# A change to a kernel

A Trainium2 kernel in raw Bass. Each change is traced through the code before it is run; then its result is given, and at the end why.

## The inputs

From the reference program:

~~~python
kernel_name = 'mk_cond_resid_d2_seqx_r2_b13ec0'
~~~

The reference program's inputs, by name, type and shape:

~~~text
x: float32 [8, 1024, 512]
cond_512: float32 [8, 256]
L0_cond_weight: float32 [512, 512]
L0_cond_bias: float32 [512]
L0_cond_affine_w: float32 [512, 256]
L0_cond_affine_b: float32 [512]
L1_cond_k_aff_w: float32 [512, 256]
L1_cond_k_aff_b: float32 [512]
L1_cond_k_w: float32 [512, 512]
L1_cond_k_b: float32 [512]
L1_cond_o_aff_w: float32 [512, 256]
L1_cond_o_aff_b: float32 [512]
L1_cond_o_w: float32 [512, 512]
L1_cond_o_b: float32 [512]
~~~

## The kernel

This version passes the check below. Lines that stand in the diff are not repeated here, as marked.

~~~python
from contextlib import ExitStack
import concourse.bass as bass
from concourse import mybir
F32 = mybir.dt.float32
F32R = mybir.dt.float32r
ALU = mybir.AluOpType
ACT = mybir.ActivationFunctionType
AX_X = mybir.AxisListType.X
P = 128
HEADS = 16
EPS = 1e-8
CLAMP = 256.0
DMA = 16
def build(nc, xT, condT, wT, affT, aff_b, lin_b, block_ones, token_mask, head_diag, dim_eye, outT):
    F, NT = xT.shape
    SD, B = condT.shape
    HD = F // HEADS
    KB = F // P
    SB = SD // P
    HR = P // HD
    T = 256
    N = NT // T
    PER_BATCH = NT // B // T
    TB = T // HR
    TG = P // HEADS
    NG = T // TG
    GJ = NG // HR
    NC = HEADS + HD
    SU = NG // GJ
    PB = 512 // P
    NPB = GJ // PB
    W = TB // HR
    DEPTH = 4
    NX1 = DEPTH + 1
    NLB = 3
    GAIN = (float(SD) ** -0.5, 1.0, 1.0)
    SCALE = float(HD) ** -0.5
    L0, K, O = range(3)
    assert HR == 4 and TG == 8 and GJ * NC <= 512 and NG * HEADS == 512 and W == 2 * GJ
    xT_v = xT.rearrange("(k p) t -> p k t", p=P)
    outT_v = outT.rearrange("(k p) t -> p k t", p=P)
    with ExitStack() as ctx:
        def sb(name, shape, dt=F32):
            return ctx.enter_context(nc.sbuf_tensor(name, [P] + shape, dt))
        def ps(name, shape):
            return ctx.enter_context(nc.psum_tensor(name, [P] + shape, F32))
        def sem(name):
            return ctx.enter_context(nc.semaphore(name))
        w_hi = [sb(f"w_hi{l}", [KB, F], F32R) for l in range(3)]
        w_lo = [sb(f"w_lo{l}", [KB, F], F32R) for l in range(3)]
        style = [sb(f"style{l}", [KB, B]) for l in range(3)]
        style_sq = [sb(f"style_sq{l}", [KB, B]) for l in range(3)]
        demod = [sb(f"demod{l}", [KB, B]) for l in range(3)]
        norm = [sb(f"norm{l}", [KB, B]) for l in range(3)]
        affb_sb = [sb(f"affb{l}", [KB]) for l in range(3)]
        bias_sb = [sb(f"bias{l}", [KB]) for l in range(3)]
        cond_sb = sb("cond", [SB, B])
        ones_f = sb("ones_f", [P])
        ones_r = sb("ones_r", [P], F32R)
        tok_mask = sb("tok_mask", [TG])
        diag = sb("diag", [HEADS])
        eye = sb("eye", [HD])
        x_sb = sb("x", [2, KB, T])
        x1_sb = sb("x1", [NX1, KB, T])
        x_hi, x_lo = sb("x_hi", [KB, T], F32R), sb("x_lo", [KB, T], F32R)
        x1_hi, x1_lo = sb("x1_hi", [KB, T], F32R), sb("x1_lo", [KB, T], F32R)
        kx_sb = sb("kx", [2, KB, T])
        k_rhs = sb("k_rhs", [NC, TB])
        k_bd = sb("k_bd", [HR * HEADS, TB])
        sv_sb = sb("sv", [2, NG, NC])
        mx = sb("mx", [NG])
        mx_hi, mx_lo = sb("mx_hi", [NG], F32R), sb("mx_lo", [NG], F32R)
        md_hi, md_lo = sb("md_hi", [NG, HEADS], F32R), sb("md_lo", [NG, HEADS], F32R)
        ex = sb("ex", [NG, HEADS])
        ex_hi, ex_lo = sb("ex_hi", [NG, HEADS], F32R), sb("ex_lo", [NG, HEADS], F32R)
        rcp = sb("rcp", [NG, HEADS])
        err = sb("err", [NG, HEADS])
        prob = sb("prob", [NG, HEADS])
        p_bd = sb("p_bd", [NG, TG, HEADS])
        y_sb = sb("y", [HEADS, HR, W])
        yr_sb = sb("yr", [KB, T])
        y_hi, y_lo = sb("y_hi", [2, KB, T], F32R), sb("y_lo", [2, KB, T], F32R)
        o_sb = sb("o", [2, KB, T])
        def halves(t, a, b, n=2):
            names = [f"d{d}" for d in range(len(t.shape) - 1)]
            flat = t.rearrange(f"p {' '.join(names)} -> p ({' '.join(names)})")
            return [flat[:, h * a * b:(h + 1) * a * b].rearrange("p (a b) -> p a b", a=a) for h in range(n)]
        aff_v = [halves(t, SB, F, 1)[0] for t in (o_sb[:, 0], y_sb[:, :, :, :], yr_sb[:, :, :])]
        w_raw = halves(p_bd[:, :, :, :], KB, F) + halves(sv_sb[:, :, :, :], KB, F, 1)
        w_sq = halves(k_bd[:, :, :], KB, F, 1) + halves(x1_sb[:, 1:NX1], KB, F)
        lin_ps = ps("lin_ps", [NLB, 512])
# ... lines 92 to 98 stand in the diff
        st_o = [sem(f"st_o{i}") for i in range(2)]
# ... lines 100 to 140 stand in the diff
            def load_x(c):
                if c >= 2:
                    sp.wait_ge(v_x1, 2 * (c - 1))
                sp.dma_start(x_sb[:, c % 2], xT_v[:, :, c * T:(c + 1) * T]).then_inc(ld_x[c % 2], DMA)
# ... lines 145 to 183 stand in the diff
        @block.tensor
        def _(pe):
            operands = {L0: (x_hi, x_lo), K: (x1_hi, x1_lo)}
# ... lines 187 to 204 stand in the diff
            def styles(l):
                pe.wait_ge(ld_first, DMA * FIRST)
                if l:
                    pe.wait_ge(ld_small, DMA * SMALL)
                    pe.wait_ge(v_style, l)
                for m in range(KB):
                    for s in range(SB):
                        mm = pe.matmul(y_ps[:, 0, (l * KB + m) * B:(l * KB + m + 1) * B],
                                       aff_v[l][:, s, m * P:(m + 1) * P], cond_sb[:, s, :],
                                       start=(s == 0), stop=(s == SB - 1))
                mm.then_inc(pe_style, 1)
# ... lines 216 to 222 stand in the diff
                for m in range(KB):
                    for k in range(KB):
                        mm = pe.matmul(y_ps[:, 1, (l * KB + m) * B:(l * KB + m + 1) * B],
# ... lines 226 to 244 stand in the diff
                    mm = pe.matmul(cd_ps[:, :], ones_r[:, :], r[:, :, :].rearrange("p g h -> p (g h)"),
                                   start=(r is hi), stop=(r is lo))
# ... lines 247 to 252 stand in the diff
                    if q % PB == 0 and c:
                        pe.wait_ge(a_y, NPB * (c - 1) + q // PB + 1)
                    for j in range(HR):
                        grp = j * GJ + q
                        mm = pe.matmul(y_ps[HD * j:HD * (j + 1), q // PB, (q % PB) * P:(q % PB + 1) * P],
                                       sv_sb[:, c % 2, grp, HEADS:NC],
# ... lines 259 to 285 stand in the diff
                act.wait_ge(pe_lin, done(l, c, m))
                b = c // PER_BATCH
                src = lin_ps[:, block_no[(l, c, m)] % NLB, 0:T]
                if l == O:
                    src = src.rearrange("p (j b w) -> p j b w", j=HR, b=HR)
                act.activation(out, src, ACT.Identity, bias=bias_sb[l][:, m:m + 1],
                               scale=demod[l][:, m, b:b + 1]).then_inc(a_lin, 1)
            def hi_part(l, c, h, out, src, raised):
                b = c // PER_BATCH
                for k in range(h * KB // 2, (h + 1) * KB // 2):
                    a = act.activation(out[:, k], src[:, k], ACT.Copy, scale=style[l][:, k, b:b + 1])
                a.then_inc(raised, 1)
            def x_hi_of(c, h):
                act.wait_ge(ld_x[c % 2], DMA * (c // 2 + 1))
# ... lines 300 to 336 stand in the diff
            def guess_reciprocal(c):
                act.wait_ge(pe_d, c + 1)
                act.activation(rcp[:], cd_ps[:, :].rearrange("p (g h) -> p g h", h=HEADS), ACT.Ln).then_inc(a_ln, 1)
                act.wait_ge(a_ln, c + 1)
                act.activation(rcp[:], rcp[:], ACT.Exp, scale=-1.0).then_inc(a_rcp, 1)
            def x1_hi_of(c, h):
                if c and h == 0:
                    act.wait_ge(pe_lin, done(K, c - 1, KB - 1))
                act.wait_ge(v_x1, 2 * c + h + 1)
# ... lines 346 to 351 stand in the diff
            def evacuate_scores(c, j):
# ... lines 353 to 359 stand in the diff
                               s_ps[:, j % 2, 0:GJ * NC].rearrange("p (g n) -> p g n", n=NC),
                               ACT.Copy).then_inc(a_sv, 1)
# ... lines 362 to 367 stand in the diff
                               ACT.Copy).then_inc(a_y, 1)
# ... lines 369 to 413 stand in the diff
                b = c // PER_BATCH
                dve.wait_ge(made, 2 * c + h + 1)
                for k in range(h * KB // 2, (h + 1) * KB // 2):
                    v = dve.scalar_tensor_tensor(out=out[:, k], in0=src[:, k], scalar=style[l][:, k, b:b + 1],
                                                 in1=hi[:, k], op0=ALU.mult, op1=ALU.subtract)
                v.then_inc(raised, 1)
            def x_lo_of(c, h):
                lo_part(L0, c, h, x_lo, x_sb[:, c % 2], x_hi, a_xhi, v_xlo)
            def x1_lo_of(c, h):
                lo_part(K, c, h, x1_lo, x1_sb[:, c % NX1], x1_hi, a_x1hi, v_x1lo)
            def y_lo_of(c, h):
                lo_part(O, c, h, y_lo[:, c % 2], yr_sb, y_hi[:, c % 2], a_yhi, v_ylo)
            def style_of(l):
                dve.wait_ge(pe_style, l + 1)
                dve.scalar_tensor_tensor(
                    out=style[l][:], in0=y_ps[:, 0, l * KB * B:(l + 1) * KB * B].rearrange("p (k b) -> p k b", b=B),
                    scalar=GAIN[l], in1=affb_sb[l][:].unsqueeze(2).to_broadcast([P, KB, B]),
# ... lines 431 to 470 stand in the diff
                dve.tensor_scalar(x1h, x1h, CLAMP, -CLAMP, ALU.min, ALU.max).then_inc(v_clip, 1)
                dve.wait_ge(v_clip, 2 * c + h + 1)
                dve.tensor_tensor(x1h, x1h, x_sb[:, c % 2, h * half:(h + 1) * half], ALU.add).then_inc(v_x1, 1)
            def maxima(c):
                dve.wait_ge(a_sv, SU * (c + 1))
                dve.tensor_reduce(out=mx[:], in_=sv_sb[:, c % 2, :, 0:HEADS], axis=AX_X,
                                  op=ALU.max).then_inc(v_max, 1)
                dve.wait_ge(v_max, c + 1)
                dve.tensor_copy(mx_hi[:], mx[:]).then_inc(v_mhi, 1)
                dve.wait_ge(v_mhi, c + 1)
                dve.tensor_tensor(mx_lo[:], mx[:], mx_hi[:], ALU.subtract).then_inc(v_mlo, 1)
                dve.wait_ge(v_mlo, c + 1)
                for src, dst in ((mx_hi, md_hi), (mx_lo, md_lo)):
                    v = dve.tensor_tensor(dst[:], src[:].unsqueeze(2).to_broadcast([P, NG, HEADS]),
                                          diag[:].unsqueeze(1).to_broadcast([P, NG, HEADS]), ALU.mult)
                v.then_inc(v_diag, 1)
            def finish(c, h):
                oh = o_sb[:, c % 2, h * half:(h + 1) * half]
                dve.wait_ge(a_lin, done(O, c, (h + 1) * half - 1))
                dve.tensor_tensor(oh, oh, x1_sb[:, c % NX1, h * half:(h + 1) * half], ALU.add).then_inc(v_out, 1)
            half = KB // 2
            def refine_reciprocal(c):
                dve.wait_ge(a_rcp, c + 1)
                dve.tensor_tensor(err[:], rcp[:], cd_ps[:, :].rearrange("p (g h) -> p g h", h=HEADS),
                                  ALU.mult).then_inc(v_err, 1)
                dve.wait_ge(v_err, c + 1)
                dve.scalar_tensor_tensor(out=rcp[:], in0=err[:], scalar=2.0, in1=rcp[:],
                                         op0=ALU.subtract, op1=ALU.mult).then_inc(v_rcp, 1)
                dve.wait_ge(v_rcp, c + 1)
                dve.scalar_tensor_tensor(out=prob[:], in0=rcp[:], scalar=-1.0, in1=ex[:],
                                         op0=ALU.mult, op1=ALU.mult).then_inc(v_prob, 1)
# ... lines 502 to 508 stand in the diff
                dve.wait_ge(pe_c, c + 1)
                dve.tensor_tensor(ex[:], sv_sb[:, c % 2, :, 0:HEADS],
                                  cd_ps[:, :].rearrange("p (g h) -> p g h", h=HEADS),
                                  ALU.subtract).then_inc(v_sub, 1)
            def split_exponentials(c):
                dve.wait_ge(a_exp, c + 1)
                dve.tensor_copy(ex_hi[:], ex[:]).then_inc(v_ehi, 1)
                dve.wait_ge(v_ehi, c + 1)
# ... lines 517 to 542 stand in the diff
           ("L1_cond_o_w", "L1_cond_o_aff_w", "L1_cond_o_aff_b", "L1_cond_o_b"))
def kernel(**inputs):
    import numpy as np
    import concourse.bacc as bacc
    from concourse.bass_utils import run_bass_kernel_spmd
    x = np.asarray(inputs["x"])
    B, L, F = x.shape
    part = np.arange(P)
    cols = lambda v: np.ascontiguousarray(np.asarray(v).reshape(F // P, P).T)
    turned = lambda a: np.ascontiguousarray(np.asarray(a).T)
    arrays = {"xT": turned(x.reshape(B * L, F)), "condT": turned(inputs["cond_512"])}
    for l, (w, aw, ab, b) in enumerate(_LAYERS):
        arrays[f"wT{l}"], arrays[f"affT{l}"] = turned(inputs[w]), turned(inputs[aw])
        arrays[f"aff_b{l}"], arrays[f"lin_b{l}"] = cols(inputs[ab]), cols(inputs[b])
    HD = F // HEADS
    arrays["block_ones"] = (part[:, None] // HEADS == part[None, :] // HEADS).astype(np.float32)
    arrays["token_mask"] = (part[:, None] // HEADS == np.arange(P // HEADS)[None, :]).astype(np.float32)
    arrays["head_diag"] = (part[:, None] % HEADS == np.arange(HEADS)[None, :]).astype(np.float32)
    arrays["dim_eye"] = (part[:, None] % HD == np.arange(HD)[None, :]).astype(np.float32)
    nc = bacc.Bacc("TRN2", target_bir_lowering=False, num_devices=1)
    d = {n: nc.dram_tensor(n, a.shape, mybir.dt.from_np(a.dtype), kind="ExternalInput").ap() for n, a in arrays.items()}
    outT = nc.dram_tensor("outT", (F, B * L), F32, kind="ExternalOutput").ap()
    three = lambda n: [d[f"{n}{l}"] for l in range(3)]
    build(nc, d["xT"], d["condT"], three("wT"), three("affT"), three("aff_b"), three("lin_b"),
          d["block_ones"], d["token_mask"], d["head_diag"], d["dim_eye"], outT)
    r = run_bass_kernel_spmd(nc, [arrays], core_ids=[0])
    return np.ascontiguousarray(r.results[0]["outT"].T).reshape(B, L, F)
~~~

## The check

Each version is built for the chip and then run in the instruction-level simulator with its race detector on. The run must end, and the outputs must be finite and agree with the reference within bounds. A version can fail by a data race, a semaphore race, a deadlock, NaN or inf, wrong values, a read of memory that it has not written, or a refusal by the build. The simulator fills memory that was never written with NaN and refuses most reads of bytes that still belong to an earlier tile.

## Change 1, to the kernel above

~~~diff
--- before.py
+++ after.py
@@ -92,7 +92,7 @@
         s_ps = ps("s_ps", [2, 512])
         cd_ps = ps("cd_ps", [512])
         y_ps = ps("y_ps", [NPB, 512])
-        ld_const = [sem(f"ld_const{l}") for l in range(3)]
+        ld_w = [[sem(f"ld_w{l}_{h}") for h in range(2)] for l in range(3)]
         ld_first, ld_small = sem("ld_first"), sem("ld_small")
         ld_x = [sem(f"ld_x{i}") for i in range(2)]
         ld_kbd = sem("ld_kbd")
@@ -100,41 +100,67 @@
         g_zero = sem("g_zero")
         v_eye = sem("v_eye")
         pe_style, v_style = sem("pe_style"), sem("v_style")
-        v_ssq, v_wsq, g_wsq = sem("v_ssq"), sem("v_wsq"), sem("g_wsq")
+        v_ssq, a_wsq, g_wsq = sem("v_ssq"), sem("a_wsq"), sem("g_wsq")
         pe_norm, v_norm, a_norm, v_demod = sem("pe_norm"), sem("v_norm"), sem("a_norm"), sem("v_demod")
         a_whi, v_wlo, a_ones = sem("a_whi"), sem("v_wlo"), sem("a_ones")
         pe_lin, a_lin = sem("pe_lin"), sem("a_lin")
         a_xhi, v_xlo = sem("a_xhi"), sem("v_xlo")
         v_clip, v_x1 = sem("v_clip"), sem("v_x1")
         a_x1hi, v_x1lo = sem("a_x1hi"), sem("v_x1lo")
-        a_krhs = sem("a_krhs")
+        a_krhs, v_krhs = sem("a_krhs"), sem("v_krhs")
         pe_s, a_sv = sem("pe_s"), sem("a_sv")
         v_max, v_mhi, v_mlo, v_diag = sem("v_max"), sem("v_mhi"), sem("v_mlo"), sem("v_diag")
         pe_c, v_sub, a_exp = sem("pe_c"), sem("v_sub"), sem("a_exp")
         v_ehi, v_elo, pe_d = sem("v_ehi"), sem("v_elo"), sem("pe_d")
         a_ln, a_rcp, v_err, v_rcp = sem("a_ln"), sem("a_rcp"), sem("v_err"), sem("v_rcp")
-        v_prob, v_pbd = sem("v_prob"), sem("v_pbd")
-        pe_pv, a_y, v_yr = sem("pe_pv"), sem("a_y"), sem("v_yr")
+        v_prob, v_pbd, a_pbd = sem("v_prob"), sem("v_pbd"), sem("a_pbd")
+        pe_pv, a_y, v_yr, a_yr = sem("pe_pv"), sem("a_y"), sem("v_yr"), sem("a_yr")
         a_yhi, v_ylo = sem("a_yhi"), sem("v_ylo")
         v_out = sem("v_out")
+        def blocks(l, c, ms=range(KB)):
+            return [("lin", l, c, m) for m in ms] if c >= 0 else []
+        def score_units(c, js=range(SU)):
+            return [("scores", c, j) for j in js] if c >= 0 else []
+        def one(step, c):
+            return [(step, c)] if c >= 0 else []
         def pe_steps(i):
-            def blocks(l, c):
-                return [("lin", l, c, m) for m in range(KB)] if 0 <= c < N else []
-            def one(step, c):
-                return [(step, c)] if 0 <= c < N else []
-            l0, k, h = blocks(L0, i), blocks(K, i), KB // 2
-            o = blocks(O, i - 4)
-            return (l0[:h] + one("max", i - 2) + l0[h:] + [("setup", K)] * (i == 0) + [("setup", O)] * (i == 1)
-                    + o[:1] + one("sum", i - 2) + o[1:] + k
-                    + one("scores", i - 1) + one("pv", i - 2))
+            if i == 0:
+                return (blocks(L0, 0, [0]) + [("norms", L0)] + blocks(L0, 0, [1, 2]) + [("styles", K)]
+                        + blocks(L0, 0, [3]) + [("norms", K), ("styles", O)] + blocks(K, 0))
+            if i == 1:
+                return blocks(L0, 1) + [("norms", O)] + blocks(K, 1) + score_units(0)
+            if i < DEPTH:
+                return (blocks(L0, i, [0, 1]) + one("max", i - 2) + blocks(L0, i, [2, 3]) + one("sum", i - 2)
+                        + score_units(i - 1) + blocks(K, i) + one("pv", i - 2))
+            return (blocks(L0, i, [0, 1]) + one("max", i - 2) + blocks(L0, i, [2, 3]) + blocks(O, i - 4, [0, 1])
+                    + one("sum", i - 2) + blocks(O, i - 4, [2, 3]) + blocks(K, i) + score_units(i - 1)
+                    + one("pv", i - 2))
+        last = N - 1
+        SHARED_Y, SHARED_P = N - 3, N - 2
+        pe_program = one("styles", L0) + [step for i in range(N) for step in pe_steps(i)]
+        pe_program += (
+            blocks(O, last - 3, [0]) + one("max", last - 1) + blocks(O, last - 3, [1])
+            + score_units(last, [0, 1]) + one("sum", last - 1) + score_units(last, [2, 3])
+            + blocks(O, last - 3, [2, 3]) + one("max", last) + one("pv", last - 1)
+            + blocks(O, last - 2, [0]) + one("sum", last) + blocks(O, last - 2, [1, 2, 3])
+            + blocks(O, last - 1, [0]) + one("pv", last) + blocks(O, last - 1, [1, 2, 3]) + blocks(O, last))
         block_no = {}
-        ITER = N + DEPTH
-        for i in range(ITER):
-            for step in pe_steps(i):
-                if step[0] == "lin":
-                    block_no[step[1:]] = len(block_no)
+        for step in pe_program:
+            if step[0] == "lin":
+                block_no[step[1:]] = len(block_no)
         def done(l, c, m):
             return block_no[(l, c, m)] + 1
+        def heads_to_partitions(copy, j):
+            y_v = y_sb[:, :, :, :].rearrange("p h b w -> p h (b w)")
+            for hr in range(HR):
+                inst = copy(yr_sb[HD * hr:HD * (hr + 1), :, j * TB:(j + 1) * TB], y_v[HD * j:HD * (j + 1), hr::HR, :])
+            return inst
+        def kx_to_block(copy, c, part):
+            tb, h = part // 2, part % 2
+            for hr in range(h * HR // 2, (h + 1) * HR // 2):
+                inst = copy(k_rhs[HD * tb:HD * (tb + 1), hr:HEADS:HR, :],
+                            kx_sb[HD * hr:HD * (hr + 1), c % 2, :, tb * TB:(tb + 1) * TB])
+            return inst
         block = ctx.enter_context(nc.Block())
         @block.sync
         def _(sp):
@@ -145,39 +171,60 @@
             def load_affine(l, landed):
                 sp.dma_start(aff_v[l], affT[l].rearrange("(s p) f -> p s f", p=P)).then_inc(landed, DMA)
                 sp.dma_start(affb_sb[l][:], aff_b[l]).then_inc(landed, DMA)
+            def load_weights(l, h):
+                ks = slice(h * KB // 2, (h + 1) * KB // 2)
+                sp.dma_start(w_raw[l][:, ks], wT[l].rearrange("(k p) f -> p k f", p=P)[:, ks]).then_inc(
+                    ld_w[l][h], DMA)
+            def spread_k(c):
+                if c == 0:
+                    sp.wait_ge(g_zero, 1)
+                else:
+                    sp.wait_ge(pe_s, SU * c)
+                for tb in range(HR):
+                    if c == last and tb >= HR // 2:
+                        sp.wait_ge(v_krhs, 2 * (tb + 1) - HR)
+                    else:
+                        sp.wait_ge(a_krhs, 2 * (HR * c + tb + 1))
+                    sp.dma_start(k_bd[HD * tb:HD * (tb + 1), tb * HEADS:(tb + 1) * HEADS, :],
+                                 k_rhs[HD * tb:HD * (tb + 1), 0:HEADS, :]).then_inc(ld_kbd, DMA)
+            def store(c, h, parts):
+                ks = slice(h * KB // parts, (h + 1) * KB // parts)
+                sp.wait_ge(v_out, 2 * c + 2 * (h + 1) // parts)
+                sp.dma_start(outT_v[:, ks, c * T:(c + 1) * T], o_sb[:, c % 2, ks]).then_inc(st_o[c % 2], DMA)
             sp.dma_start(cond_sb[:], condT.rearrange("(s p) b -> p s b", p=P)).then_inc(ld_first, DMA)
             load_affine(L0, ld_first)
             load_x(0)
-            for l in (K, O):
-                sp.dma_start(w_raw[l], wT[l].rearrange("(k p) f -> p k f", p=P)).then_inc(ld_const[l], DMA)
-                load_affine(l, ld_small)
+            load_weights(L0, 0)
+            load_weights(L0, 1)
+            load_affine(K, ld_small)
+            load_weights(K, 0)
+            load_weights(K, 1)
             for l in range(3):
                 sp.dma_start(bias_sb[l][:], lin_b[l]).then_inc(ld_small, DMA)
+            load_affine(O, ld_small)
             for src, dst in [(block_ones, ones_f), (token_mask, tok_mask), (head_diag, diag), (dim_eye, eye)]:
                 sp.dma_start(dst[:], src).then_inc(ld_small, DMA)
-            for i in range(ITER):
+            load_weights(O, 0)
+            load_weights(O, 1)
+            for i in range(N):
                 if i + 1 < N:
                     load_x(i + 1)
-                c = i - 1
-                if 0 <= c < N:
-                    if c == 0:
-                        sp.wait_ge(g_zero, 1)
-                    else:
-                        sp.wait_ge(pe_s, SU * c)
-                    for tb in range(HR):
-                        sp.wait_ge(a_krhs, 2 * (HR * c + tb + 1))
-                        sp.dma_start(k_bd[HD * tb:HD * (tb + 1), tb * HEADS:(tb + 1) * HEADS, :],
-                                     k_rhs[HD * tb:HD * (tb + 1), 0:HEADS, :]).then_inc(ld_kbd, DMA)
-                c = i - 4
-                if 0 <= c < N:
-                    sp.wait_ge(v_out, 2 * (c + 1))
-                    sp.dma_start(outT_v[:, :, c * T:(c + 1) * T], o_sb[:, c % 2]).then_inc(st_o[c % 2], DMA)
+                if i >= 1:
+                    spread_k(i - 1)
+                if i >= DEPTH:
+                    store(i - 4, 0, 1)
+            spread_k(last)
+            for c in range(N - DEPTH, last):
+                store(c, 0, 1)
+            for h in range(2):
+                store(last, h, 2)
             for b in range(2):
-                sp.wait_ge(st_o[b], DMA * len(range(b, N, 2)))
+                sp.wait_ge(st_o[b], DMA * (len(range(b, N, 2)) + (b == last % 2)))
         @block.gpsimd
         def _(pool):
             for l in (K, O):
-                pool.wait_ge(ld_const[l], DMA)
+                for h in range(2):
+                    pool.wait_ge(ld_w[l][h], DMA)
                 pool.tensor_tensor(w_sq[l], w_raw[l], w_raw[l], ALU.mult).then_inc(g_wsq, 1)
             pool.wait_ge(pe_norm, 1)
             pool.memset(k_bd[:, :, :], 0.0).then_inc(g_zero, 1)
@@ -187,18 +234,19 @@
             split = {L0: (a_xhi, v_xlo), K: (a_x1hi, v_x1lo), O: (a_yhi, v_ylo)}
             def linear(l, c, m):
                 n = block_no[(l, c, m)]
-                if m == 0:
-                    pe.wait_ge(split[l][0], 2 * (c + 1))
-                    pe.wait_ge(split[l][1], 2 * (c + 1))
-                    if c == 0:
-                        pe.wait_ge(a_whi, l + 1)
-                        pe.wait_ge(v_wlo, l + 1)
                 if n >= NLB:
                     pe.wait_ge(a_lin, n - NLB + 1)
                 hi, lo = (y_hi[:, c % 2], y_lo[:, c % 2]) if l == O else operands[l]
                 passes = [(k, w, r) for k in range(KB)
                           for w, r in ((w_hi[l], hi), (w_hi[l], lo), (w_lo[l], hi))]
                 for q, (k, w, r) in enumerate(passes):
+                    if m == 0 and q in (0, len(passes) // 2):
+                        h = int(q > 0)
+                        pe.wait_ge(split[l][0], 2 * c + h + 1)
+                        pe.wait_ge(split[l][1], 2 * c + h + 1)
+                        if c == 0:
+                            pe.wait_ge(a_whi, 2 * l + h + 1)
+                            pe.wait_ge(v_wlo, 2 * l + h + 1)
                     mm = pe.matmul(lin_ps[:, n % NLB, 0:T], w[:, k, m * P:(m + 1) * P], r[:, k, :],
                                    start=(q == 0), stop=(q == len(passes) - 1))
                 mm.then_inc(pe_lin, 1)
@@ -216,7 +264,7 @@
             def norms(l):
                 pe.wait_ge(v_ssq, l + 1)
                 if l == L0:
-                    pe.wait_ge(v_wsq, 1)
+                    pe.wait_ge(a_wsq, 1)
                 else:
                     pe.wait_ge(g_wsq, l)
                     pe.wait_ge(v_norm, l)
@@ -226,19 +274,19 @@
                                        w_sq[l][:, k, m * P:(m + 1) * P], style_sq[l][:, k, :],
                                        start=(k == 0), stop=(k == KB - 1))
                 mm.then_inc(pe_norm, 1)
-            def scores(c):
-                pe.wait_ge(ld_kbd, DMA * HR * (c + 1))
-                if c == 0:
-                    pe.wait_ge(v_eye, 1)
-                for j in range(SU):
-                    if SU * c + j >= 2:
-                        pe.wait_ge(a_sv, SU * c + j - 1)
-                    for q in range(GJ):
-                        for u in range(2):
-                            g = j * W + 2 * q + u
-                            mm = pe.matmul(s_ps[64 * u:64 * u + 64, j % 2, q * NC:(q + 1) * NC],
-                                           k_bd[:, :, g], k_rhs[:, :, g], start=True, stop=True)
-                    mm.then_inc(pe_s, 1)
+            def scores(c, j):
+                if j == 0:
+                    pe.wait_ge(ld_kbd, DMA * HR * (c + 1))
+                    if c == 0:
+                        pe.wait_ge(v_eye, 1)
+                if SU * c + j >= 2:
+                    pe.wait_ge(a_sv, SU * c + j - 1)
+                for q in range(GJ):
+                    for u in range(2):
+                        g = j * W + 2 * q + u
+                        mm = pe.matmul(s_ps[64 * u:64 * u + 64, j % 2, q * NC:(q + 1) * NC],
+                                       k_bd[:, :, g], k_rhs[:, :, g], start=True, stop=True)
+                mm.then_inc(pe_s, 1)
             def over_token(c, ready, hi, lo, raised):
                 pe.wait_ge(ready, c + 1)
                 for r in (hi, lo):
@@ -247,6 +295,8 @@
                 mm.then_inc(raised, 1)
             def pv(c):
                 pe.wait_ge(v_pbd, c + 1)
+                if c >= SHARED_P:
+                    pe.wait_ge(a_pbd, c - SHARED_P + 1)
                 if c == 0:
                     pe.wait_ge(v_norm, 3)
                 for q in range(GJ):
@@ -259,27 +309,18 @@
                                        p_bd[:, grp].rearrange("p t h -> p (t h)"), start=True, stop=True)
                     if q % PB == PB - 1:
                         mm.then_inc(pe_pv, 1)
-            styles(L0)
-            norms(L0)
-            for i in range(ITER):
-                for step in pe_steps(i):
-                    if step[0] == "lin":
-                        linear(*step[1:])
-                    elif step[0] == "setup":
-                        styles(step[1])
-                        norms(step[1])
-                    elif step[0] == "pv":
-                        pv(step[1])
-                    elif step[0] == "scores":
-                        scores(step[1])
-                    elif step[0] == "max":
-                        if step[1] == 0:
-                            pe.wait_ge(a_ones, 1)
-                        else:
-                            pe.wait_ge(v_err, step[1])
-                        over_token(step[1], v_diag, md_hi, md_lo, pe_c)
-                    else:
-                        over_token(step[1], v_elo, ex_hi, ex_lo, pe_d)
+            def maxima_over_token(c):
+                if c == 0:
+                    pe.wait_ge(a_ones, 1)
+                else:
+                    pe.wait_ge(v_err, c)
+                over_token(c, v_diag, md_hi, md_lo, pe_c)
+            def sums_over_token(c):
+                over_token(c, v_elo, ex_hi, ex_lo, pe_d)
+            stages = {"lin": linear, "styles": styles, "norms": norms, "scores": scores, "pv": pv,
+                      "max": maxima_over_token, "sum": sums_over_token}
+            for stage, *args in pe_program:
+                stages[stage](*args)
         @block.scalar
         def _(act):
             def evacuate(l, c, m, out):
@@ -300,37 +341,39 @@
                 if c:
                     act.wait_ge(pe_lin, done(L0, c - 1, KB - 1))
                 hi_part(L0, c, h, x_hi, x_sb[:, c % 2], a_xhi)
-            def layer_setup(l):
-                act.wait_ge(ld_const[l], DMA)
-                act.activation(w_hi[l][:], w_raw[l], ACT.Copy).then_inc(a_whi, 1)
+            def weights_hi(l, h):
+                ks = slice(h * KB // 2, (h + 1) * KB // 2)
+                act.wait_ge(ld_w[l][h], DMA)
+                act.activation(w_hi[l][:, ks], w_raw[l][:, ks], ACT.Copy).then_inc(a_whi, 1)
+            def copy(out, src):
+                return act.activation(out, src, ACT.Copy)
             def roots(l):
                 act.wait_ge(v_norm, l + 1)
                 act.activation(norm[l][:], norm[l][:], ACT.Sqrt).then_inc(a_norm, 1)
             def copy_k(c, part):
-                tb, h = part // 2, part % 2
                 if part == 0:
                     act.wait_ge(a_lin, done(K, c, KB - 1))
                     if c:
                         act.wait_ge(pe_s, SU * c)
-                for hr in range(h * HR // 2, (h + 1) * HR // 2):
-                    a = act.activation(k_rhs[HD * tb:HD * (tb + 1), hr:HEADS:HR, :],
-                                       kx_sb[HD * hr:HD * (hr + 1), c % 2, :, tb * TB:(tb + 1) * TB], ACT.Copy)
-                a.then_inc(a_krhs, 1)
-            act.dma_start(w_raw[0], wT[0].rearrange("(k p) f -> p k f", p=P)).then_inc(ld_const[0], DMA)
-            layer_setup(L0)
+                kx_to_block(copy, c, part).then_inc(a_krhs, 1)
             act.wait_ge(v_style, 1)
             x_hi_of(0, 0)
+            weights_hi(L0, 0)
             x_hi_of(0, 1)
+            weights_hi(L0, 1)
+            act.activation(w_sq[L0], w_raw[L0], ACT.Square).then_inc(a_wsq, 1)
+            weights_hi(K, 0)
             roots(L0)
-            layer_setup(K)
+            weights_hi(K, 1)
             act.wait_ge(ld_small, DMA * SMALL)
             act.activation(ones_r[:], ones_f[:], ACT.Copy).then_inc(a_ones, 1)
             act.wait_ge(v_demod, 1)
             def roots_of_k(_):
                 roots(K)
                 act.wait_ge(v_demod, 2)
+            def weights_hi_of_o(_, h):
+                weights_hi(O, h)
             def roots_of_o(_):
-                layer_setup(O)
                 roots(O)
                 act.preload_act_table_set("natural_log_exp_and_others")
                 act.wait_ge(v_demod, 3)
@@ -346,6 +389,8 @@
                 hi_part(K, c, h, x1_hi, x1_sb[:, c % NX1], a_x1hi)
             def y_hi_of(c, h):
                 act.wait_ge(v_yr, c + 1)
+                if c >= SHARED_Y:
+                    act.wait_ge(a_yr, c - SHARED_Y + 1)
                 if c >= 2:
                     act.wait_ge(pe_lin, done(O, c - 2, KB - 1))
                 hi_part(O, c, h, y_hi[:, c % 2], yr_sb, a_yhi)
@@ -353,7 +398,7 @@
                 if c >= 2 and j == 0:
                     act.wait_ge(pe_pv, NPB * (c - 1))
                 if c == 0 and j == 0:
-                    act.wait_ge(v_wlo, 3)
+                    act.wait_ge(v_wlo, 6)
                     act.wait_ge(g_wsq, 2)
                 act.wait_ge(pe_s, SU * c + j + 1)
                 act.activation(sv_sb[:, c % 2, j * GJ:(j + 1) * GJ, :],
@@ -362,6 +407,8 @@
             def evacuate_y(c, k):
                 if c and k == 0:
                     act.wait_ge(v_yr, c)
+                    if c > SHARED_Y:
+                        act.wait_ge(a_yr, c - SHARED_Y)
                 act.wait_ge(pe_pv, NPB * c + k + 1)
                 act.activation(y_sb[:, :, :, k * 2 * PB:(k + 1) * 2 * PB].rearrange("p h b w -> p w b h"),
                                y_ps[:, k, :].rearrange("p (w b h) -> p w b h", b=HR, h=HEADS),
@@ -369,45 +416,85 @@
             def exponentials(c):
                 act.wait_ge(v_sub, c + 1)
                 act.activation(ex[:], ex[:], ACT.Exp, scale=SCALE).then_inc(a_exp, 1)
-            for i in range(ITER):
+            def spread_some(c):
+                act.wait_ge(v_prob, c + 1)
+                act.wait_ge(pe_pv, NPB * c)
+                for t in range(TG // 2, TG):
+                    a = act.activation(p_bd[:, :, t, :], prob[:], ACT.Copy, scale=tok_mask[:, t:t + 1])
+                a.then_inc(a_pbd, 1)
+            def copy_some_y(c):
+                act.wait_ge(a_y, NPB * (c + 1))
+                act.wait_ge(a_yhi, 2 * c)
+                act.wait_ge(v_ylo, 2 * c)
+                a = None
+                for j in range(HR // 2, HR):
+                    a = heads_to_partitions(copy, j)
+                a.then_inc(a_yr, 1)
+            def l0_out(c, m):
+                if m == 0 and c >= NX1:
+                    act.wait_ge(v_out, 2 * (c - DEPTH))
+                if m == 0 and c in (1, 3):
+                    act.wait_ge(pe_norm, 2 if c == 1 else 3)
+                evacuate(L0, c, m, x1_sb[:, c % NX1, m])
+            def k_out(c, m):
+                if m == 0 and c >= 2:
+                    act.wait_ge(a_krhs, 2 * HR * (c - 1))
+                evacuate(K, c, m, kx_sb[:, c % 2, m])
+            def o_out(c, m):
+                if m == 0 and c >= 2:
+                    act.wait_ge(st_o[c % 2], DMA * (c // 2))
+                evacuate(O, c, m, o_sb[:, c % 2, m].rearrange("p (b j w) -> p j b w", b=HR, j=HR))
+            def act_steps(i):
                 c0, c1, c2, c3, c4 = range(i, i - 5, -1)
-                if 5 <= i < N:
-                    act.wait_ge(v_out, 2 * (i - 4))
-                if i in (1, 3):
-                    act.wait_ge(pe_norm, 2 if i == 1 else 3)
-                def l0_out(c, m):
-                    evacuate(L0, c, m, x1_sb[:, c % NX1, m])
-                def k_out(c, m):
-                    if m == 0 and c >= 2:
-                        act.wait_ge(a_krhs, 2 * HR * (c - 1))
-                    evacuate(K, c, m, kx_sb[:, c % 2, m])
-                def o_out(c, m):
-                    if m == 0 and c >= 2:
-                        act.wait_ge(st_o[c % 2], DMA * (c // 2))
-                    evacuate(O, c, m, o_sb[:, c % 2, m].rearrange("p (b j w) -> p j b w", b=HR, j=HR))
+                if i == 0:
+                    return [(0, l0_out, 0), (0, l0_out, 1), (0, l0_out, 2), (0, l0_out, 3),
+                            (0, x1_hi_of, 0), (0, x1_hi_of, 1), (0, roots_of_k), (1, x_hi_of, 0), (1, x_hi_of, 1),
+                            (0, k_out, 0), (0, weights_hi_of_o, 0), (0, k_out, 1), (0, weights_hi_of_o, 1),
+                            (0, k_out, 2), (0, k_out, 3), (0, copy_k, 0), (0, copy_k, 1)]
+                if i == 1:
+                    return [(0, copy_k, 2), (1, l0_out, 0), (0, copy_k, 3), (0, copy_k, 4), (1, l0_out, 1),
+                            (0, copy_k, 5), (0, copy_k, 6), (1, l0_out, 2), (0, copy_k, 7), (1, l0_out, 3),
+                            (1, x1_hi_of, 0), (1, x1_hi_of, 1), (0, roots_of_o), (2, x_hi_of, 0), (1, k_out, 0),
+                            (2, x_hi_of, 1), (1, k_out, 1), (1, k_out, 2), (1, k_out, 3)] + [
+                            (0, evacuate_scores, j) for j in range(SU)] + [(1, copy_k, 0), (1, copy_k, 1)]
+                if i < DEPTH:
+                    return [
+                        (c1, copy_k, 2), (c0, l0_out, 0), (c1, copy_k, 3), (c1, copy_k, 4), (c0, l0_out, 1),
+                        (c1, copy_k, 5), (c1, copy_k, 6), (c0, l0_out, 2), (c2, exponentials), (c1, copy_k, 7),
+                        (c0, l0_out, 3), (c0, x1_hi_of, 0), (c0, x1_hi_of, 1), (c2, guess_reciprocal),
+                        (c1, evacuate_scores, 0), (i + 1, x_hi_of, 0), (c1, evacuate_scores, 1), (i + 1, x_hi_of, 1),
+                        (c1, evacuate_scores, 2), (c3, y_hi_of, 0), (c1, evacuate_scores, 3), (c3, y_hi_of, 1),
+                        (c0, k_out, 0), (c0, k_out, 1), (c0, k_out, 2), (c0, k_out, 3),
+                        (c2, evacuate_y, 0), (c0, copy_k, 0), (c2, evacuate_y, 1), (c0, copy_k, 1)]
                 order = [
-                    (c0, l0_out, 0), (c1, copy_k, 2), (c0, l0_out, 1), (c1, copy_k, 3), (c0, l0_out, 2),
-                    (c2, exponentials), (c0, l0_out, 3), (c0, x1_hi_of, 0),
-                    (c4, o_out, 0), (c0, x1_hi_of, 1), (c2, guess_reciprocal), (c4, o_out, 1),
-                    (c1, copy_k, 4), (c4, o_out, 2), (c1, copy_k, 5), (c4, o_out, 3), (c1, copy_k, 6),
-                    (0 - i, roots_of_k), (1 - i if i else -1, roots_of_o),
-                    (c0, k_out, 0), (c1, copy_k, 7), (c0, k_out, 1), (c0, k_out, 2), (c0, k_out, 3),
+                    (c0, l0_out, 0), (c1, copy_k, 2), (c1, copy_k, 3), (c0, l0_out, 1), (c1, copy_k, 4),
+                    (c0, l0_out, 2), (c2, exponentials), (c0, l0_out, 3), (c1, copy_k, 5), (c0, x1_hi_of, 0),
+                    (c4, o_out, 0), (c0, x1_hi_of, 1), (c4, o_out, 1), (c2, guess_reciprocal),
+                    (c1, copy_k, 6), (c4, o_out, 2), (c1, copy_k, 7), (c4, o_out, 3),
+                    (c0, k_out, 0), (c0, k_out, 1), (c0, k_out, 2), (c0, k_out, 3),
                     (i + 1, x_hi_of, 0), (c1, evacuate_scores, 0), (i + 1, x_hi_of, 1),
                     (c1, evacuate_scores, 1), (c3, y_hi_of, 0), (c1, evacuate_scores, 2), (c3, y_hi_of, 1),
                     (c1, evacuate_scores, 3), (c2, evacuate_y, 0), (c0, copy_k, 0), (c2, evacuate_y, 1),
                     (c0, copy_k, 1)]
-                if i == 0:
-                    at = order.index((c0, k_out, 0))
-                    order[at:at] = [(1, x_hi_of, 0), (1, x_hi_of, 1)]
-                    order = [o for n, o in enumerate(order) if n < at + 2 or o[1] is not x_hi_of]
-                if i >= N:
-                    order = [(c1, copy_k, p) for p in range(2, 2 * HR)] + [
-                        (c2, exponentials), (c4, o_out, 0), (c2, guess_reciprocal), (c4, o_out, 1), (c4, o_out, 2),
-                        (c4, o_out, 3), (c3, y_hi_of, 0), (c3, y_hi_of, 1)] + [
-                        (c1, evacuate_scores, j) for j in range(SU)] + [(c2, evacuate_y, 0), (c2, evacuate_y, 1)]
-                for c, step, *args in order:
-                    if 0 <= c < N:
-                        step(c, *args)
+                if i == last:
+                    order = order[:-4] + [(last, copy_k, part) for part in range(HR)] + [
+                        (c2, evacuate_y, 0), (c2, evacuate_y, 1)]
+                return order
+            act_tail = [
+                (last - 3, o_out, 0), (last - 1, exponentials), (last - 3, o_out, 1),
+                (last - 2, copy_some_y), (last, evacuate_scores, 0), (last - 2, y_hi_of, 0),
+                (last, evacuate_scores, 1), (last - 2, y_hi_of, 1), (last - 1, guess_reciprocal),
+                (last, evacuate_scores, 2), (last, evacuate_scores, 3), (last - 3, o_out, 2),
+                (last - 1, spread_some), (last - 3, o_out, 3), (last, exponentials),
+                (last - 1, evacuate_y, 0), (last - 1, evacuate_y, 1), (last - 2, o_out, 0), (last - 1, copy_some_y),
+                (last, guess_reciprocal), (last - 2, o_out, 1), (last - 1, y_hi_of, 0), (last - 1, y_hi_of, 1),
+                (last - 2, o_out, 2), (last - 2, o_out, 3), (last, spread_some), (last - 1, o_out, 0),
+                (last, evacuate_y, 0), (last, evacuate_y, 1), (last, copy_some_y), (last - 1, o_out, 1),
+                (last - 1, o_out, 2), (last, y_hi_of, 0), (last, y_hi_of, 1), (last - 1, o_out, 3),
+                (last, o_out, 0), (last, o_out, 1), (last, o_out, 2), (last, o_out, 3)]
+            for c, step, *args in [s for i in range(N) for s in act_steps(i)] + act_tail:
+                if 0 <= c < N:
+                    step(c, *args)
         @block.vector
         def _(dve):
             def lo_part(l, c, h, out, src, hi, made, raised):
@@ -431,40 +518,44 @@
                     op0=ALU.mult, op1=ALU.add).then_inc(v_style, 1)
                 dve.wait_ge(v_style, l + 1)
                 dve.tensor_tensor(style_sq[l][:], style[l][:], style[l][:], ALU.mult).then_inc(v_ssq, 1)
-            def weights_lo(l):
-                dve.wait_ge(a_whi, l + 1)
-                dve.tensor_tensor(w_lo[l][:], w_raw[l], w_hi[l][:], ALU.subtract).then_inc(v_wlo, 1)
+            def weights_lo(l, h):
+                ks = slice(h * KB // 2, (h + 1) * KB // 2)
+                dve.wait_ge(a_whi, 2 * l + h + 1)
+                dve.tensor_tensor(w_lo[l][:, ks], w_raw[l][:, ks], w_hi[l][:, ks], ALU.subtract).then_inc(v_wlo, 1)
             def demod_of(l):
                 dve.wait_ge(pe_norm, l + 1)
                 dve.tensor_scalar(norm[l][:], y_ps[:, 1, l * KB * B:(l + 1) * KB * B]
                                   .rearrange("p (k b) -> p k b", b=B), EPS, None, ALU.add).then_inc(v_norm, 1)
                 dve.wait_ge(a_norm, l + 1)
                 dve.reciprocal(demod[l][:], norm[l][:]).then_inc(v_demod, 1)
-            dve.wait_ge(ld_const[L0], DMA)
-            dve.tensor_tensor(w_sq[L0], w_raw[L0], w_raw[L0], ALU.mult).then_inc(v_wsq, 1)
             dve.wait_ge(ld_first, DMA * FIRST)
             style_of(L0)
-            weights_lo(L0)
             x_lo_of(0, 0)
+            weights_lo(L0, 0)
             x_lo_of(0, 1)
+            weights_lo(L0, 1)
+            weights_lo(K, 0)
             demod_of(L0)
-            weights_lo(K)
+            weights_lo(K, 1)
             dve.wait_ge(ld_small, DMA * SMALL)
+            style_of(K)
             dve.tensor_copy(k_rhs[:, HEADS:NC, :], eye[:].unsqueeze(2).to_broadcast([P, HD, TB])).then_inc(v_eye, 1)
-            style_of(K)
             def copy_y(c, h):
-                tiles = range(h * HR // 2, (h + 1) * HR // 2)
+                if h and c >= SHARED_Y:
+                    return
                 dve.wait_ge(a_y, NPB * (c + 1))
                 if c:
                     dve.wait_ge(a_yhi, 2 * c)
                     dve.wait_ge(v_ylo, 2 * c)
-                y_v = y_sb[:, :, :, :].rearrange("p h b w -> p h (b w)")
-                for j in tiles:
-                    for hr in range(HR):
-                        v = dve.tensor_copy(yr_sb[HD * hr:HD * (hr + 1), :, j * TB:(j + 1) * TB],
-                                            y_v[HD * j:HD * (j + 1), hr::HR, :])
-                if HR - 1 in tiles:
+                for j in range(h * HR // 2, (h + 1) * HR // 2):
+                    v = heads_to_partitions(dve.tensor_copy, j)
+                if h or c >= SHARED_Y:
                     v.then_inc(v_yr, 1)
+            def copy_k(c):
+                dve.wait_ge(a_lin, done(K, c, KB - 1))
+                dve.wait_ge(pe_s, SU * c)
+                for part in range(HR, 2 * HR):
+                    kx_to_block(dve.tensor_copy, c, part).then_inc(v_krhs, 1)
             def make_x1(c, h):
                 x1h = x1_sb[:, c % NX1, h * half:(h + 1) * half]
                 dve.wait_ge(a_lin, done(L0, c, (h + 1) * half - 1))
@@ -502,7 +593,7 @@
             def spread_probabilities(c):
                 dve.wait_ge(v_prob, c + 1)
                 dve.wait_ge(pe_pv, NPB * c)
-                for t in range(TG):
+                for t in range(TG if c < SHARED_P else TG // 2):
                     v = dve.tensor_scalar(p_bd[:, :, t, :], prob[:], tok_mask[:, t:t + 1], None, ALU.mult)
                 v.then_inc(v_pbd, 1)
             def subtract_maxima(c):
@@ -517,26 +608,35 @@
                 dve.tensor_tensor(ex_lo[:], ex[:], ex_hi[:], ALU.subtract).then_inc(v_elo, 1)
             def demod_of_k(_):
                 demod_of(K)
+            def weights_lo_of_o(_):
+                style_of(O)
+                weights_lo(O, 0)
+                weights_lo(O, 1)
             def demod_of_o(_):
-                style_of(O)
-                weights_lo(O)
                 demod_of(O)
-            for i in range(ITER):
+            def dve_steps(i):
                 c0, c1, c2, c3, c4 = range(i, i - 5, -1)
                 order = [
                     (c2, subtract_maxima), (c0, make_x1, 0), (c2, split_exponentials), (c0, make_x1, 1),
-                    (c3, copy_y, 0), (c0, x1_lo_of, 0), (c0, x1_lo_of, 1),
-                    (0 - i, demod_of_k), (1 - i if i else -1, demod_of_o),
+                    (c0, x1_lo_of, 0), (c3, copy_y, 0), (c0, x1_lo_of, 1),
+                    (0 - i, demod_of_k), (i - 1 if i < 2 else -1, demod_of_o),
                     (c2, refine_reciprocal), (c4, finish, 0), (c2, spread_probabilities), (c4, finish, 1),
-                    (c3, copy_y, 1), (i + 1, x_lo_of, 0), (i + 1, x_lo_of, 1),
+                    (c3, copy_y, 1), (i + 1, x_lo_of, 0), (i + 1, x_lo_of, 1), (0 - i, weights_lo_of_o),
                     (c3, y_lo_of, 0), (c3, y_lo_of, 1), (c1, maxima)]
-                if i >= N:
-                    order = [(c2, subtract_maxima), (c2, split_exponentials), (c3, copy_y, 0),
-                             (c2, refine_reciprocal), (c2, spread_probabilities), (c3, copy_y, 1),
-                             (c4, finish, 0), (c4, finish, 1), (c3, y_lo_of, 0), (c3, y_lo_of, 1), (c1, maxima)]
-                for c, step, *args in order:
-                    if 0 <= c < N:
-                        step(c, *args)
+                if i == last:
+                    order[-1:] = [(last, copy_k), (c1, maxima)]
+                return order
+            dve_tail = [
+                (last - 2, copy_y, 0), (last - 1, subtract_maxima), (last - 2, y_lo_of, 0), (last - 1, split_exponentials),
+                (last - 2, y_lo_of, 1), (last - 3, finish, 0), (last - 1, refine_reciprocal), (last, maxima),
+                (last - 1, spread_probabilities), (last - 3, finish, 1), (last, subtract_maxima),
+                (last, split_exponentials), (last - 1, copy_y, 0), (last, refine_reciprocal),
+                (last - 1, y_lo_of, 0), (last - 1, y_lo_of, 1), (last - 2, finish, 0), (last, spread_probabilities),
+                (last - 2, finish, 1), (last, copy_y, 0), (last, y_lo_of, 0), (last, y_lo_of, 1), (last - 1, finish, 0),
+                (last - 1, finish, 1), (last, finish, 0), (last, finish, 1)]
+            for c, step, *args in [s for i in range(N) for s in dve_steps(i)] + dve_tail:
+                if 0 <= c < N:
+                    step(c, *args)
 FIRST, SMALL = 3, 11
 _LAYERS = (("L0_cond_weight", "L0_cond_affine_w", "L0_cond_affine_b", "L0_cond_bias"),
            ("L1_cond_k_w", "L1_cond_k_aff_w", "L1_cond_k_aff_b", "L1_cond_k_b"),
~~~

### Trace

1. Hunks in order.
   - Semaphores: `ld_const` becomes `ld_w[l][h]`, `v_wsq` becomes `a_wsq`, and `v_krhs`, `a_pbd`, `a_yr` are new.
   - One `pe_program` replaces per-iteration `pe_steps`, and `block_no` comes from it. Helpers `heads_to_partitions` and `kx_to_block` are shared.
   - SP: half-weight loads, `spread_k`, `store` (last chunk in two parts).
   - Pool: waits on both halves.
   - PE: half-way waits in `linear`, `scores(c, j)`, `a_pbd` in `pv`.
   - ACT: half weights, `Square` for `w_sq[L0]`, new orders, `spread_some`, `copy_some_y`, a tail.
   - DVE: half `weights_lo`, `copy_k(last)`, half `copy_y` and half `spread_probabilities` late, a tail.

2. Sizes: HR=4 and HEADS=16 give HD=32, F=512, KB=4; T=256, TB=64, GJ=8, SU=4, NPB=2. `x1_sb` slots 1,2 alias `w_sq[K]` and slots 3,4 alias `w_sq[O]`. `p_bd` holds `w_raw` of L0 and K, `sv_sb` holds O's, and `k_bd` is `w_sq[L0]`.

3. Do the aliases still release in time?
   - `l0_out(1,0)` waits `pe_norm` 2 and `l0_out(3,0)` waits 3; slots 2 and 4 follow in ACT order.
   - `evacuate_scores(0,0)` waits `v_wlo` 6 (three layers times two halves) and `g_wsq` 2, which frees `sv_sb`.
   - `k_bd` is written by `Square` (`a_wsq`), read by `norms(L0)`, then cleared after `pe_norm` 1.
   - `p_bd` is overwritten only after `v_prob` 1. That lies behind `norms(L0)` and `norms(K)`, which waited on `a_wsq` and `g_wsq`.
   All close.

4. Half counts. `weights_hi` order is L0 0,1, K 0,1, O 0,1, so `2*l+h+1` names the right half; `weights_lo` has the same order. In `linear`, 12 passes put q=6 at k=2, the first k of half 1, and later m follow on PE. `ld_small`: 2+3+2+4 = 11 DMAs = `SMALL`. `ld_first` stays 3.

5. Start-up cycle?
   - PE: styles L0, block (L0,0,0), norms L0, blocks 1 and 2, styles K, block 3, which needs `a_lin` 1. ACT evacuates only after `v_demod` 1.
   - `v_demod` 1 needs `pe_norm` 1 and `a_norm` 1. `pe_norm` 1 needs `a_wsq`, ahead of `roots(L0)` on ACT.
   - DVE `weights_lo(K,0)` needs `a_whi` 3, also issued before `roots(L0)`.
   - `style_of(K)` needs `pe_style` 2, reached after three blocks that fit in NLB=3 banks.
   No cycle. `style_of(O)` needs `pe_style` 3, after `norms(K)`; `weights_lo(O,1)` needs `a_whi` 6, after `k_out(0,1)`. `roots_of_o` sits after `x1_hi_of(1,1)`, as DVE's `demod_of_o` sits after `x1_lo_of(1,1)`, and `norms(O)` follows blocks (L0,1).

6. PSUM set-up banks: styles use `y_ps` bank 0 and norms bank 1. `styles(O)` waits `v_style` 2 and `norms(O)` waits `v_norm` 2, so PE never writes a bank that DVE is reading. The Trainium skill's PSUM page makes same-bank, same-quadrant access by two engines an error; these waits prevent it.

7. Does ACT evacuate in PE block order, since `a_lin` is a bare count? i<4: L0 0–3, K 0–3 on both. i≥4: L0, O(i-4), K on both. Tail: O(last-3), O(last-2), O(last-1), O(last), m rising, on both. The order matches, so `done` stays exact and `n - NLB + 1` names the bank's previous user.

8. Trip i=2: PE runs L0 [0,1], max(0), L0 [2,3], sum(0), scores(1), K(2), pv(0). Scores(1) needs `ld_kbd` 128, hence all eight `copy_k(1)`. `copy_k(1,7)` follows `exponentials(0)`, which needs max(0); both precede. `guess_reciprocal(0)` needs sum(0), and `x_lo_of(3,0)` needs `x_hi_of(3,0)`, after `evacuate_scores(1,0)`. All advance. Trip i=4 adds O(0), whose `y_hi` and `y_lo` came in trip 3; `make_x1(4,1)` and `x1_hi_of(4,1)` precede any ACT wait on sum(2).

9. Shared K copy for `last`: ACT does parts 0–3, DVE parts 4–7 (tb 2,3). SP waits `a_krhs` 8·last+2 and +4, then `v_krhs` 2 and 4. DVE waits `a_lin` for K and `pe_s` SU·last, so old PE reads of `k_rhs` are over, and `ld_kbd` preceded those scores. `k_out` never needs the missing four counts: its largest wait is 8(last-1).

10. Shared probabilities: could `refine_reciprocal(last)` overwrite `prob` while `spread_some(last-1)` reads it? The refine waits `a_rcp` last+1. ACT issues `guess_reciprocal(last)` after `spread_some(last-1)`, and the PSUM page of the Trainium skill calls the ScalarE queue strict FIFO; the Ln/Exp pair's increment lands behind that read. `p_bd` t 4–7 is written after `pe_pv` NPB·c, and `pv` waits both `v_pbd` and `a_pbd` 1, 2. Ordered.

11. Shared y: for c ≥ last-2 DVE moves j 0,1 and raises `v_yr`; ACT moves j 2,3 and raises `a_yr`. `y_hi_of` waits both, and `y_lo_of` follows `a_yhi`. Overwriting `yr_sb` waits `a_yhi` 2c and `v_ylo` 2c on both engines. `evacuate_y` waits `v_yr` c and `a_yr` c-(last-2) before rewriting `y_sb`. Counts agree.

12. Tail walk.
   - Does DVE `y_lo_of(last-2,0)` ahead of `split_exponentials(last-1)` block? It needs `y_hi_of(last-2,0)`, behind `evacuate_scores(last,0)`; PE gives that before sum(last-1). No.
   - `maxima(last)` needs four evacuations, all before `spread_some(last-1)`.
   - `finish(last-3,1)` needs `o_out(last-3,3)`, before `exponentials(last)`.
   - sum(last) follows O(last-2,0), ready since `y_lo_of(last-2,1)`.
   - `copy_y(last,0)` needs pv(last), after O(last-1,0), whose y was split earlier.
   - O(last,0) needs evacuation of (last-1,1), which precedes `y_hi_of(last)`.
   It drains.

13. Output: `store(last,h,2)` waits 2·last+h+1 and moves two k each; the final `st_o` wait adds one DMA for `last % 2`. `o_out(last,0)` waits on store(last-2) alone, before the last stores can be issued. Operands: ACT `Copy` with a pointer scale was already used by `hi_part`, and `tok_mask` was covered by ACT's `ld_small` wait.

14. Weighing: no fault found. The riskiest new access is ACT's read of `prob` in `spread_some(last-1)` against DVE's next write, closed by `dve.wait_ge(a_rcp, c + 1)`. Forecast: the build finishes, the run drains and the values agree, with the residual doubt on ordering inside the long reshuffled schedule.

Verdict before the run: it passes the check (chance of passing: 87 in 100).

### Result

The version passed the check.

## Why change 1 passed

A near version deadlocked:

~~~text
DeadlockException: Deadlock detected!
simulate(): machine quiescent with 7 timeline(s) still parked — deadlock:
  Core 0: PE waits for ACT, ACT waits for PE.
  Core 0: PE is stuck at I-9114 (EventSemaphore, just before kernel.py:307): a_pbd (Sem155) is 0 and must be >= 1. ACT I-12304 (Activation, kernel.py:421) would add 1, but comes 33 instructions after I-12253, where ACT is stuck; 1 more instruction would add to it.
  Core 0: ACT is stuck at I-12253 (Activation, kernel.py:411): pe_pv (Sem156) is 58 and must be >= 59. PE I-9130 (Matmult, kernel.py:307) would add 1, but comes 16 instructions after I-9114, where PE is stuck; 5 more instructions would add to it.
[cut]
~~~

From that version to this one (the hunks that bear on the fault; 7 others are left out):

~~~diff
--- before.py
+++ after.py
@@ -137,5 +137,5 @@
                     + one("pv", i - 2))
         last = N - 1
-        SHARED = N - 3
+        SHARED_Y, SHARED_P = N - 3, N - 2
         pe_program = one("styles", L0) + [step for i in range(N) for step in pe_steps(i)]
         pe_program += (
@@ -296,6 +296,6 @@
             def pv(c):
                 pe.wait_ge(v_pbd, c + 1)
-                if c >= SHARED:
-                    pe.wait_ge(a_pbd, c - SHARED + 1)
+                if c >= SHARED_P:
+                    pe.wait_ge(a_pbd, c - SHARED_P + 1)
                 if c == 0:
                     pe.wait_ge(v_norm, 3)
@@ -592,5 +594,5 @@
                 dve.wait_ge(v_prob, c + 1)
                 dve.wait_ge(pe_pv, NPB * c)
-                for t in range(TG if c < SHARED else TG // 2):
+                for t in range(TG if c < SHARED_P else TG // 2):
                     v = dve.tensor_scalar(p_bd[:, :, t, :], prob[:], tok_mask[:, t:t + 1], None, ALU.mult)
                 v.then_inc(v_pbd, 1)
~~~

The fragile place is the hand-over of half the probability spread to ACT. `spread_some` appears only in `act_tail`, for `last - 1` and `last`, so `a_pbd` gets two increments. `pv(last - 2)` is still in the main program, at i = last. The line that keeps it right is `SHARED_Y, SHARED_P = N - 3, N - 2` with `if c >= SHARED_P:`. The first chunk that waits is last-1, for 1, then last, for 2. In `spread_probabilities`, `TG if c < SHARED_P else TG // 2` leaves DVE all eight token slots for last-2.

The near version used one `SHARED = N - 3`. There `pv(last - 2)` waited for `a_pbd` 1. The message shows ACT stuck at `pe_pv` 58, needing 59. Since 59 = 2·29 + 0 + 1, this is `evacuate_y(29, 0)`, so last is 31 and N is 32. ACT's first `a_pbd` increment comes 33 instructions after that, in the tail, and only one more follows it. PE waits for ACT and ACT for PE. Three waits would also have had two increments.

The y threshold stays at N-3, because `copy_some_y` runs for three chunks, last-2 to last. The deciding rule, that a wait needs an increment issued ahead of whatever depends on it, comes from the code and the message.

The trace in hindsight. Step 10 holds the deciding count: "`pv` waits both `v_pbd` and `a_pbd` 1, 2", matching two `spread_some` entries. It does not go on to `pv(last-2)`, the main-program step that must stay exempt. Step 12 walks the tail but starts after that step, and step 14 names the `prob` overwrite as riskiest, where the near version broke at the threshold. The pass settles in the simulator the doubt about ordering in the long schedule; it settles nothing about the chip.

To carry over. When part of a stage moves to another engine for the last chunks only, list the chunks for which the new producer is actually scheduled and check that the consumer's first wait names the first of them, including chunks that finish in the main loop.
